# A change to a kernel

A Trainium2 kernel in raw Bass. Each change is traced through the code before it is run; then its result is given, and at the end why.

## The inputs

The reference program's inputs, by name, type and shape:

~~~text
L0_attn_x: float32 [8, 512, 128]
L0_attn_Wq: float32 [1024, 128]
L0_attn_Wk: float32 [1024, 128]
L0_attn_Wv: float32 [1024, 128]
L0_attn_Wo: float32 [128, 1024]
L0_attn_bo: float32 [128]
L0_attn_q_scale: float32 [16, 1, 64]
L0_attn_k_scale: float32 [16, 1, 64]
L0_ffn_proj_w: float32 [8, 128]
L0_ffn_proj_b: float32 [8]
L0_ffn_expert_bias: float32 [8]
L0_ffn_fc1_w: float32 [8, 256, 128]
L0_ffn_fc1_b: float32 [8, 256]
L0_ffn_fc2_w: float32 [8, 128, 256]
L0_ffn_fc2_b: float32 [8, 128]
L0_ffn_sh1_w: float32 [512, 128]
L0_ffn_sh1_b: float32 [512]
L0_ffn_sh2_w: float32 [128, 512]
L0_ffn_sh2_b: float32 [128]
L0_c: float32 [8, 128]
L0_wmod: float32 [128, 768]
~~~

## The kernel

This version passes the check below. Parts that the changes do not touch are left out, as marked.

~~~python
from contextlib import ExitStack
import concourse.bass as bass
from concourse import mybir
P = 128
ALU = mybir.AluOpType
ACT = mybir.ActivationFunctionType
AX = mybir.AxisListType
F32 = mybir.dt.float32
F32R = mybir.dt.float32r
I32 = mybir.dt.int32
U32 = mybir.dt.uint32
LN_EPS = 1e-5
# ... lines 13 to 20 left out
def after(engine, semaphore, value):
    if not (isinstance(value, int) and value <= 0):
        engine.wait_ge(semaphore, value)
def rsqrt_guess(nc, out, half, x, done):
    nc.vector.tensor_scalar(half, x, -0.5, None, ALU.mult)
    nc.vector.tensor_scalar(out.bitcast(I32), x.bitcast(I32), -0.5, RSQRT_MAGIC, ALU.mult, ALU.add).then_inc(done, 1)
def rsqrt_newton(nc, pool, out, half, tmp, c15, step, done):
    for k in range(3):
        if k:
            pool.wait_ge(step, done + 4 * k)
        nc.gpsimd.tensor_tensor(tmp, out, out, ALU.mult).then_inc(step, 1)
        pool.wait_ge(step, done + 4 * k + 1)
        nc.gpsimd.tensor_tensor(tmp, tmp, half, ALU.mult).then_inc(step, 1)
        pool.wait_ge(step, done + 4 * k + 2)
        nc.gpsimd.tensor_tensor(tmp, tmp, c15, ALU.add).then_inc(step, 1)
        pool.wait_ge(step, done + 4 * k + 3)
        nc.gpsimd.tensor_tensor(out, out, tmp, ALU.mult).then_inc(step, 1)
NEWTON_OPS = 12
def adaln_attention_moe(nc, x, Wq, Wk, Wv, Wo, bo, q_scale, k_scale, proj_w, proj_b, expert_bias,
                        fc1_w, fc1_b, fc2_w, fc2_b, sh1_w, sh1_b, sh2_w, sh2_b, c, wmod, out):
    B, N, C = x.shape
    H, DH = q_scale.shape[0], q_scale.shape[2]
    E, EH = fc1_b.shape
    SH = sh1_b.shape[0]
    NT = N // P
    HP = H // 2
# ... lines 47 to 53 left out
    with ExitStack() as whole:
        whole.enter_context(nc.allow_non_contiguous_dma(reason="a few small vectors go on partitions"))
        def alloc(scope):
            def sb(name, shape, dt=F32):
                return scope.enter_context(nc.sbuf_tensor(name, shape, dt))
            def pb(name, shape=(P, 512)):
                return scope.enter_context(nc.psum_tensor(name, list(shape), F32))
            def sem(name):
                return scope.enter_context(nc.semaphore(name))
            return sb, pb, sem
        sb, pb, sem = alloc(whole)
# ... lines 65 to 73 left out
        bank = [pb(f"bank{i}") for i in range(3)]
# ... lines 75 to 81 left out
        TILES = SH // P + E * (EH // P)
        SHT = SH // P
# ... lines 84 to 87 left out
        gate_rows = free[:, 0:E * N].rearrange("p (e n) -> p e n", e=E)
        y_sum, yT = free[:, E * N:(E + 1) * N], free[:, (E + 1) * N:(E + 2) * N]
# ... lines 90 to 95 left out
        def high_h2(q):
            cols = slice(q * N, (q + 1) * N)
            nc.scalar.activation(h2_h[:, cols], h2_all[:, cols], ACT.Copy).then_inc(s_h2h, 1)
        def low_h2(pool, q):
            pool.wait_ge(s_h2h, q + 1)
            cols = slice(q * N, (q + 1) * N)
            nc.gpsimd.tensor_tensor(h2_l[:, cols], h2_all[:, cols], h2_h[:, cols].bitcast(F32),
                                    ALU.subtract).then_inc(s_h2l, 1)
        with ExitStack() as scope:
# ... lines 105 to 139 left out
            def aggregate(dve, count):
# ... lines 141 to 144 left out
                nc.vector.tensor_scalar(var_eps[:], mean_var[:, :, 1], LN_EPS, None, ALU.add).then_inc(ve_done, 1)
                nc.vector.tensor_scalar(neg_mean[:], mean_var[:, :, 0], -1.0, None, ALU.mult).then_inc(nm_done, 1)
# ... lines 147 to 149 left out
            def inverse_std(pool, count):
# ... lines 151 to 154 left out
                nc.gpsimd.tensor_tensor(ln_shift[:], neg_mean[:], rstd[:], ALU.mult).then_inc(shift_done, 1)
# ... lines 156 to 162 left out
            with ExitStack() as scope0:
# ... lines 164 to 187 left out
                with nc.Block() as block:
                    @block.sync
                    def _(sp):
                        for n, w in enumerate((Wq, Wk, Wv)):
                            sp.dma_start(raw[:, n], w.rearrange("(r p) c -> p r c", p=P)).then_inc(s_w[n], 16)
                            if n == 0:
                                sp.dma_start(x1_all[:, 0:NT], x_tok[:, 0:NT]).then_inc(x0_in, 16)
                        sp.dma_start(raw_o[:], Wo).then_inc(s_w[3], 16)
                        sp.dma_start(bo_col[:], bo.rearrange("(c o) -> c o", o=1)).then_inc(s_small, 16)
                        sp.dma_start(sh2b_col[:], sh2_b.rearrange("(c o) -> c o", o=1)).then_inc(s_small, 16)
# ... lines 198 to 202 left out
                        sp.dma_start(projT[:], proj_w.rearrange("e c -> c e")).then_inc(s_small, 16)
                        sp.dma_start(projb_row[:], proj_b.partition_broadcast(P)).then_inc(s_small, 16)
                        sp.dma_start(ebias_row[:], expert_bias.partition_broadcast(P)).then_inc(s_small, 16)
                        sp.wait_ge(s_small, 9 * 16)
                        sp.dma_start(x1_all[:, NT:], x_tok[:, NT:]).then_inc(x_in, 16)
                    @block.gpsimd
                    def _(pool):
                        nc.gpsimd.memset(ident[:], 0.0).then_inc(s_ident, 1)
                        pool.wait_ge(s_ident, 1)
                        nc.gpsimd.affine_select(out=ident[:], in_=ident[:], compare_op=ALU.not_equal, fill=1.0,
                                                base=0, pattern=[[-1, P]], channel_multiplier=1).then_inc(s_ident, 1)
# ... lines 214 to 239 left out
                    def _(act):
# ... lines 241 to 244 left out
                        for j in range(8):
                            act.wait_ge(s_wt, j + 1)
                            nc.scalar.activation(weight_part((wqkv_h, wo_h), j // 2, j % 2), bank[j][:],
                                                 ACT.Copy).then_inc(s_wh, 1)
# ... lines 249 to 252 left out
                    def _(dve):
                        dve.wait_ge(s_exp, 1)
                        nc.vector.tensor_scalar(eT[:], eT[:], 1.0, None, ALU.add).then_inc(s_silu, 1)
# ... lines 256 to 258 left out
                        nc.vector.tensor_tensor(siluT[:], eT[:], cT[:], ALU.mult).then_inc(s_silu, 1)
# ... lines 260 to 273 left out
                        nc.vector.tensor_copy(mod_sb[:], bank[0][:, 0:6 * B]).then_inc(s_mc, 1)
# ... lines 275 to 279 left out
                        for k, v in enumerate((GA, GB)):
                            nc.vector.tensor_scalar(signT[:, k], mod_sb[:, v * B:(v + 1) * B], 0.0, 2.0,
                                                    ALU.is_ge, ALU.mult).then_inc(s_mc, 1)
                            nc.vector.scalar_tensor_tensor(out=clampT[:, k], in0=mod_sb[:, v * B:(v + 1) * B],
                                                           scalar=-1.0, in1=mod_sb[:, v * B:(v + 1) * B],
                                                           op0=ALU.mult, op1=ALU.max).then_inc(s_mc, 1)
# ... lines 286 to 288 left out
                        for k, v in enumerate((GA, GB)):
                            nc.vector.scalar_tensor_tensor(out=modT[:, v], in0=signT[:, k], scalar=-1.0,
                                                           in1=clampT[:, k], op0=ALU.add, op1=ALU.mult).then_inc(s_mc, 1)
# ... lines 292 to 295 left out
            hT_h = sb("hT_h", [P, N], F32R)
            hT_l = sb("hT_l", [P, N], F32R)
# ... lines 298 to 303 left out
            probs = sb("probs", [P, 4, N])
# ... lines 305 to 308 left out
            inv_row = sb("inv_row", [P, 2, N])
            oT = sb("oT", [P, N])
            oT_h = sb("oT_h", [P, HP, N], F32R)
            oT_l = sb("oT_l", [P, HP, N], F32R)
            h1_out = sb("h1_out", [P, N])
            m_out = sb("m_out", [P, N])
            mod1 = sb("mod1", [P, 2])
            mod2 = sb("mod2", [P, 4])
            S_BANK, O_BANK, PJ_BANK = bank[0:3], bank[5], bank[6]
            FRONT_BANKS = bank[0:7] + bank[0:1]
            XT_BANK = M_BANK = bank[7]
# ... lines 320 to 364 left out
            def over_batches(engine, batch):
                batch(0)
                with engine.Fori(1, LAST) as b:
                    batch(b)
                batch(LAST)
# ... lines 370 to 390 left out
            with nc.Block() as block:
                @block.sync
                def _(sp):
                    sp.wait_ge(av_step, NT * HP * B)
                    sp.dma_start(raw_up[:, 0:SHT], sh1_w.rearrange("(r p) c -> p r c", p=P)).then_inc(s_shared, 16)
                    sp.dma_start(raw_down[:, 0:SHT], sh2_w.rearrange("c (r h) -> c r h", h=P)).then_inc(s_shared, 16)
                    sp.dma_start(raw_up[:, SHT:], fc1_w.rearrange("e (r p) c -> p (e r) c", p=P)).then_inc(s_up, 16)
                    sp.dma_start(raw_down[:, SHT:].rearrange("p (e r) h -> p e (r h)", e=E),
                                 fc2_w.rearrange("e c h -> c e h")).then_inc(s_down, 16)
                @block.tensor
                def _(pe):
                    def project(w, hp, wb, t, front=None):
# ... lines 403 to 406 left out
                        cols = slice(hp % HP * P, (hp % HP + 1) * P)
                        toks = slice(t * P, (t + 1) * P)
                        nc.tensor.matmul(o, hT_h[:, toks], wqkv_h[:, :, cols], start=True, stop=False)
                        nc.tensor.matmul(o, hT_h[:, toks], wqkv_l[:, :, cols], start=False, stop=False)
                        nc.tensor.matmul(o, hT_l[:, toks], wqkv_h[:, :, cols], start=False,
# ... lines 412 to 424 left out
                    def scores(u, hp, pair):
# ... lines 426 to 429 left out
                        toks = slice(pair * P, (pair + 1) * P)
                        own = parts[:, hp % 2]
                        for q, k in ((QH, KH), (QH, KL), (QL, KH)):
                            for head in range(2):
                                rows = slice(head * DH, (head + 1) * DH)
                                last = nc.tensor.matmul(s_bank(hp, 2 * pair + head)[:], own[rows, q, toks], own[rows, k],
# ... lines 436 to 438 left out
                    def transpose_probs(u, pair):
# ... lines 440 to 443 left out
                        for head in range(2):
                            for j in range(NT):
                                for half in range(2):
                                    rows = slice(half * DH, (half + 1) * DH)
                                    at = (NT * head + j) * DH
                                    last = nc.tensor.transpose(T2[:, half, at:at + DH],
                                                               probs[rows, (2 * pair + head) % 4, j * P:(j + 1) * P],
                                                               ident[rows, rows])
# ... lines 452 to 460 left out
                    def weigh_values(u, hp, j):
# ... lines 462 to 465 left out
                        for head in range(2):
                            rows = slice(head * DH, (head + 1) * DH)
                            cols = slice(2 * P + head * DH, 2 * P + (head + 1) * DH)
                            last = nc.tensor.matmul(O_BANK[rows, :], qkv[:, hp % 4, j, cols],
# ... lines 470 to 495 left out
                    def router(b, *free):
# ... lines 497 to 499 left out
                        for t in range(NT):
                            last = nc.tensor.matmul(M_BANK[:, t * E:(t + 1) * E], m_out[:, t * P:(t + 1) * P], projT[:],
# ... lines 502 to 552 left out
                    def batch(b):
                        for hp in range(HP):
                            slot(b, hp)
# ... lines 556 to 561 left out
                    over_batches(pe, batch)
# ... lines 563 to 571 left out
                def _(act):
                    def copy_projection(w, hp, t, bank=PJ_BANK):
                        act.wait_ge(pj_ready, NT * w + t + 1)
                        after(act, av_step, NT * (w - 4) + t + 1)
                        nc.scalar.activation(qkv[:, hp % 4, t], bank[:, 0:3 * P], ACT.Copy).then_inc(pj_copied, 1)
# ... lines 577 to 579 left out
                    def high_q(w, hp):
                        act.wait_ge(qt_ready, w + 1)
                        after(act, s_ready, S_TILES * (w - 1))
                        nc.scalar.activation(parts[:, hp % 2, QH], XT_BANK[:], ACT.Copy,
                                             scale=qk_scale[:, hp % HP:hp % HP + 1]).then_inc(qh_done, 1)
                    def high_k(w, hp):
                        act.wait_ge(kt_ready, w + 1)
                        nc.scalar.activation(parts[:, hp % 2, KH], XT_BANK[:], ACT.Copy).then_inc(kh_done, 1)
# ... lines 588 to 594 left out
                    def copy_transposed(u, hp, pair):
                        act.wait_ge(t_ready, NT * u + pair + 1)
                        nc.scalar.activation(pair_tiles(hp, pair), t_pair, ACT.Copy).then_inc(t_act, 1)
                    def copy_inverse(u, hp):
                        act.wait_ge(r_ready, u + 1)
                        after(act, o_done, u - 1)
                        nc.scalar.activation(inv_row[:, hp % 2], XT_BANK[:], ACT.Copy).then_inc(r_copied, 1)
# ... lines 602 to 617 left out
                    def keep_h2(b):
                        act.wait_ge(h2_done, b + 1)
                        nc.scalar.activation(h2_all[:, bass.ts(b, N)], m_out[:], ACT.Copy).then_inc(h2_kept, 1)
# ... lines 621 to 650 left out
                    def batch(b):
                        for hp in range(HP):
                            slot(b, hp)
# ... lines 654 to 661 left out
                    over_batches(act, batch)
# ... lines 663 to 674 left out
                def _(dve):
# ... lines 676 to 685 left out
                    def low_q(w, hp):
                        dve.wait_ge(qh_done, w + 1)
                        nc.vector.scalar_tensor_tensor(out=parts[:, hp % 2, QL], in0=XT_BANK[:],
                                                       scalar=qk_scale[:, hp % HP:hp % HP + 1],
                                                       in1=parts[:, hp % 2, QH].bitcast(F32), op0=ALU.mult,
# ... lines 691 to 707 left out
                    def normalise(u, hp):
# ... lines 709 to 711 left out
                        nc.vector.tensor_tensor(oT[:], O_BANK[:], inv_row[:, hp % 2], ALU.mult).then_inc(o_done, 1)
                    def take_mod(dst, cols, b, done, free):
                        after(dve, *free)
                        for k, v in enumerate(cols):
                            last = nc.vector.tensor_copy(dst[:, k:k + 1], modT[:, v, bass.ts(b, 1)])
                        last.then_inc(done, 1)
                    def split_h1(b, t):
                        dve.wait_ge(h1_done, b + 1)
                        after(dve, pj_ready, NT * (HP * b - 1) + t + 1)
                        toks = slice(t * P, (t + 1) * P)
# ... lines 722 to 725 left out
                    def add_y(b, k):
# ... lines 727 to 731 left out
                        nc.vector.scalar_tensor_tensor(out=m_out[:], in0=M_BANK[:], scalar=mod2[:, 0:1], in1=m_out[:],
                                                       op0=ALU.mult, op1=ALU.add).then_inc(y_more, 1)
                    def residual(b):
                        dve.wait_ge(yT_ready, b + 1)
                        rows = x1_all[:, bass.ts(b, NT)]
                        nc.vector.tensor_tensor(rows, M_BANK[:].rearrange("p (t c) -> p t c", t=NT), rows,
                                                ALU.add).then_inc(x1_done, 1)
                    def logits(b):
                        dve.wait_ge(z_ready, b + 1)
                        rows = z_all[:, bass.ts(b, NT)]
                        nc.vector.tensor_tensor(rows, M_BANK[:, 0:NT * E].rearrange("p (t e) -> p t e", t=NT),
                                                projb_row[:].unsqueeze(1).to_broadcast([P, NT, E]), ALU.add).then_inc(z_done, 1)
# ... lines 744 to 754 left out
                    def norm_first(b, hp, pair):
                        rows = norm_of(b, hp)
                        if rows and pair == 1:
                            stats_there(dve, rows[1])
                        if not is_const(b, LAST) and (hp, pair) in ((5, 1), (5, 2), (5, 3), (6, 0)):
                            split_h1(b + 1, (pair - 1) % NT)
                    def norm_last(b, hp, pair):
                        rows = norm_of(b, hp)
                        if rows and pair == 0:
                            tile_stats(rows[0])
                            if hp == H1T_HP - 1:
                                take_mod(mod1, (CA, SA), b + 1, mod1_done, (h1_done, b + 1))
                        if rows and pair == 1:
                            aggregate(dve, rows[1])
                            guess_std(dve, rows[1])
# ... lines 770 to 798 left out
                    def batch(b):
                        for hp in range(HP):
                            slot(b, hp)
# ... lines 802 to 809 left out
                    over_batches(dve, batch)
# ... lines 811 to 823 left out
                def _(pool):
                    def square_projection(w, hp, t):
# ... lines 826 to 829 left out
                        nc.gpsimd.tensor_tensor(sq[:, t], qk, qk, ALU.mult).then_inc(sq_done, 1)
                    def normalise_qk(w, hp):
# ... lines 832 to 835 left out
                        for part in range(2):
                            rows = qkv[:, hp % 4, :, part * P:(part + 1) * P].rearrange("p t (n d) -> p t n d", d=DH)
                            by = scale[:, :, 2 * part:2 * part + 2].unsqueeze(3).to_broadcast([P, NT, 2, DH])
                            nc.gpsimd.tensor_tensor(rows, rows, by, ALU.mult).then_inc(qn_done, 1)
                    def widen(u, hp):
# ... lines 841 to 843 left out
                        nc.gpsimd.tensor_tensor(inv_wide[:], src.unsqueeze(3).to_broadcast([P, NT, 2, DH]),
                                                c1.unsqueeze(2).unsqueeze(3).to_broadcast([P, NT, 2, DH]),
                                                ALU.mult).then_inc(wide_done, 1)
                    def split_o(u, hp):
                        pool.wait_ge(o_done, u + 1)
                        nc.gpsimd.tensor_tensor(oT_h[:, hp % HP], oT[:], c1.to_broadcast([P, N]), ALU.mult).then_inc(oh_done, 1)
# ... lines 850 to 873 left out
                    def batch(b):
                        for hp in range(HP):
                            slot(b, hp)
# ... lines 877 to 879 left out
                    over_batches(pool, batch)
# ... lines 881 to 890 left out
        with ExitStack() as scope:
            sb, pb, sem = alloc(scope)
            ROUTE = TT * E
            SPAN = ROUTE // P
            assert ROUTE % P == 0 and P % E == 0
            up_h = sb("up_h", [P, TILES, P], F32R)
            up_l = sb("up_l", [P, TILES, P], F32R)
            down_h = sb("down_h", [P, TILES, P], F32R)
            down_l = sb("down_l", [P, TILES, P], F32R)
            up_bias = sb("up_bias", [P, TILES])
            SPANS = P // E
            PER_ROWS = 32 // E
            b2_span = sb("b2_span", [P, PER_ROWS, C])
            gatesT = sb("gatesT", [P, ROUTE])
            shared = h2_all
            act_out = sb("act_out", [P, 4, N])
            hid_h = sb("hid_h", [P, 4, N], F32R)
            hid_l = sb("hid_l", [P, 4, N], F32R)
# ... lines 909 to 911 left out
            scratch_rows = gate_scratch.rearrange("(t e) k -> e t k", e=E)
            with ExitStack() as scope2:
# ... lines 914 to 936 left out
                def rt_tile(name, shape=(P, TT, E), dt=F32):
# ... lines 938 to 951 left out
                rev = rt_tile("rev", (P, E))
                rev_i = rt_tile("rev_i", (P, E), I32)
                ones = rt_tile("ones", (P, ROUTE))
                apart = rt_tile("apart", (P, P), I32)
                span_of = rt_tile("span_of", (P, PER_ROWS), I32)
                own_span = rt_tile("own_span", (P, PER_ROWS))
# ... lines 958 to 974 left out
                ROUNDS = SHT - 1
                FREE_CHUNKS = 2
                assert SEARCHES % ROUNDS == 0 and SEARCHES // ROUNDS <= B - FREE_CHUNKS
                TOP = 2 * (SEARCHES - 1)
                assert TOP + 2 == BITS
                def by_place(tile):
                    return tile[:].rearrange("p h (t e) -> p t h e", e=E)
                def in_pairs(tile):
                    return tile[:].rearrange("p (t h) e -> p t h e", h=SPAN)
                def weight_group(j):
                    low, high, raw = (up_l, up_h, raw_up) if j % 2 == 0 else (down_l, down_h, raw_down)
                    k = 4 * (j // 2)
                    flat = [w[:, k:k + 4].rearrange("p r c -> p (r c)") for w in (low, high)]
                    return flat[0], flat[1], weight_full[:, j % 2], raw[:, k:k + 4]
                GROUPS, FIRST_GROUPS = 2 * TILES // 4, 2 * SHT // 4
                assert GROUPS - FIRST_GROUPS == B
                weight_full = sb("weight_full", [P, 2, N])
                def group_bank(j):
                    return bank[j] if j < FIRST_GROUPS else bank[3]
                LAG2 = 3
                TURN_BANK, FIN_BANK, STATE_BANK, COUNT_BANK = bank[4:8]
# ... lines 996 to 998 left out
                H2_BANK, Y2_BANK = bank[0:2], bank[2]
                def chunks(engine, chunk):
# ... lines 1001 to 1004 left out
                with nc.Block() as block:
                    @block.sync
                    def _(sp):
                        sp.dma_start(up_bias[:, 0:SHT], sh1_b.rearrange("(r p) -> p r", p=P)).then_inc(s_bias, 16)
                        sp.dma_start(up_bias[:, SHT:], fc1_b.rearrange("e (r p) -> p (e r)", p=P)).then_inc(s_bias, 16)
                        for t in range(SPANS):
                            sp.dma_start(b2_all[t * E:(t + 1) * E, :], fc2_b).then_inc(s_bias2, 16)
                        sp.wait_ge(s_bias, 32)
                        sp.wait_ge(s_bias2, 16 * SPANS)
                    @block.gpsimd
                    def _(pool):
                        nc.gpsimd.iota(rev_i[:], pattern=[[-1, E]], base=E, channel_multiplier=0).then_inc(consts, 1)
                        nc.gpsimd.memset(ones[:], 1.0).then_inc(consts, 1)
                        pool.wait_ge(consts, 2)
                        nc.gpsimd.affine_select(out=earlier[:], in_=ones[:, 0:P], compare_op=ALU.is_gt, fill=0.0,
                                                base=0, pattern=[[1, P]], channel_multiplier=-1).then_inc(consts, 1)
                        nc.gpsimd.iota(apart[:], pattern=[[1, P]], base=P, channel_multiplier=-1).then_inc(consts, 1)
                        nc.gpsimd.iota(span_of[:], pattern=[[-E, PER_ROWS]], base=P, channel_multiplier=1).then_inc(consts, 1)
# ... lines 1023 to 1026 left out
                        def chunk(c):
                            for k in range(SHT):
                                n = SHT * c + k
                                pool.wait_ge(hi2_done, n + 1)
                                nc.gpsimd.tensor_tensor(hid_l[:, k], act_out[:, k], hid_h[:, k].bitcast(F32),
# ... lines 1032 to 1039 left out
                        pool.wait_ge(s_bias2, 16 * SPANS)
                        for j in range(PER_ROWS):
                            last = nc.gpsimd.tensor_tensor(b2_span[:, j], b2_all[:], own_span[:, j:j + 1].to_broadcast([P, C]),
                                                           ALU.mult)
                        last.then_inc(b2_made, 1)
                    @block.tensor
                    def _(pe):
# ... lines 1047 to 1065 left out
                        def up(c, k):
                            after(pe, gelu2_done, SHT * c + k - 1)
                            if k == 0:
                                pe.wait_ge(s_h2l, c + 1)
                            cols = bass.ts(c, N)
                            nc.tensor.matmul(H2_BANK[k % 2][:], up_h[:, k], h2_h[:, cols], start=True, stop=False)
                            nc.tensor.matmul(H2_BANK[k % 2][:], up_l[:, k], h2_h[:, cols], start=False, stop=False)
                            nc.tensor.matmul(H2_BANK[k % 2][:], up_h[:, k], h2_l[:, cols], start=False,
                                             stop=True).then_inc(up2_ready, 1)
                        def down(c, k):
                            if k == 0:
                                after(pe, shared_kept, c)
                            pe.wait_ge(lo2_done, SHT * c + k + 1)
                            nc.tensor.matmul(Y2_BANK[:], down_h[:, k], hid_h[:, k], start=(k == 0), stop=False)
                            nc.tensor.matmul(Y2_BANK[:], down_l[:, k], hid_h[:, k], start=False, stop=False)
                            nc.tensor.matmul(Y2_BANK[:], down_h[:, k], hid_l[:, k], start=False,
                                             stop=(k == SHT - 1)).then_inc(down2_done, 1)
                        def chunk(c, first_count=None):
                            for k in range(SHT):
# ... lines 1085 to 1087 left out
                                if k >= LAG2:
                                    down(c, k - LAG2)
                                elif not first_chunk(c):
                                    down(c - 1, SHT + k - LAG2)
# ... lines 1092 to 1109 left out
                        for k in range(SHT - LAG2, SHT):
                            down(B - 1, k)
                    @block.scalar
                    def _(act):
                        nc.scalar.activation(t1[:], z_all[:], ACT.Exp, scale=-1.0).then_inc(s_sig, 1)
                        def high_group(j):
# ... lines 1116 to 1118 left out
                            nc.scalar.activation(full, group_bank(j)[:], ACT.Copy).then_inc(s_wh, 1)
                            nc.scalar.activation(hi, group_bank(j)[:], ACT.Copy).then_inc(s_wh, 1)
                        def keep(c):
                            act.wait_ge(down2_done, SHT * (c + 1))
                            nc.scalar.activation(shared[:, bass.ts(c, N)], Y2_BANK[:], ACT.Copy).then_inc(shared_kept, 1)
                        def chunk(c):
                            for k in range(SHT):
                                n = SHT * c + k
# ... lines 1127 to 1130 left out
                                nc.scalar.activation(act_out[:, k], H2_BANK[k % 2][:], ACT.Gelu,
# ... lines 1132 to 1134 left out
                                nc.scalar.activation(hid_h[:, k], act_out[:, k], ACT.Copy).then_inc(hi2_done, 1)
# ... lines 1136 to 1145 left out
                    def _(dve):
# ... lines 1147 to 1152 left out
                        def spread(row):
                            return row[:].unsqueeze(2).to_broadcast([P, TT, E])
# ... lines 1155 to 1162 left out
                        link(nc.vector.tensor_scalar(apart[:], apart[:], E - 1, None, ALU.bitwise_and))
                        link(nc.vector.tensor_scalar(same[:], apart[:], 0.0, None, ALU.is_equal))
                        link(nc.vector.tensor_tensor(earlier[:], earlier[:], same[:], ALU.mult))
                        link(nc.vector.tensor_scalar(span_of[:], span_of[:], E * (PER_ROWS - 1), None, ALU.bitwise_and))
                        nc.vector.tensor_scalar(own_span[:], span_of[:], float(E), None, ALU.is_lt).then_inc(spans_made, 1)
                        rev_all = rev[:].unsqueeze(1).to_broadcast([P, TT, E])
                        dve.wait_ge(s_sig, 1)
                        link(nc.vector.tensor_scalar(t1[:], t1[:], 1.0, None, ALU.add))
                        link(nc.vector.reciprocal(t1[:], t1[:]))
                        link(nc.vector.tensor_tensor(t1[:], t1[:], ebias_row[:].unsqueeze(1).to_broadcast([P, TT, E]), ALU.add))
# ... lines 1173 to 1175 left out
                        link(nc.vector.tensor_tensor(t1[:], t1[:], spread(m1), ALU.mult))
                        link(nc.vector.reduce_sum(m1[:], t1[:], AX.X))
                        link(nc.vector.reciprocal(m1[:], m1[:]))
                        link(nc.vector.tensor_tensor(prob[:], t1[:], spread(m1), ALU.mult))
                        def first_max(values, best, choice):
                            link(nc.vector.reduce_max(best[:], values[:], AX.X))
                            link(nc.vector.tensor_tensor(t2[:], values[:], spread(best), ALU.is_equal))
                            link(nc.vector.tensor_tensor(t2[:], t2[:], rev_all, ALU.mult))
# ... lines 1184 to 1186 left out
                        link(nc.vector.scalar_tensor_tensor(out=t1[:], in0=top1[:], scalar=-2.0, in1=prob[:],
                                                            op0=ALU.mult, op1=ALU.add))
                        first_max(t1, m2, top2)
                        link(nc.vector.tensor_tensor(den[:], m1[:], m2[:], ALU.add))
                        link(nc.vector.tensor_scalar(den[:], den[:], CLIP, None, ALU.max))
                        link(nc.vector.reciprocal(den[:], den[:]))
                        link(nc.vector.tensor_tensor(w1[:], m1[:], den[:], ALU.mult), wait=False)
                        link(nc.vector.tensor_tensor(w2[:], m2[:], den[:], ALU.mult))
                        link(nc.vector.tensor_tensor(t1[:], top1[:], spread(w1), ALU.mult), wait=False)
                        link(nc.vector.tensor_tensor(t2[:], top2[:], spread(w2), ALU.mult))
                        link(nc.vector.tensor_tensor(by_place(weight), in_pairs(t1), in_pairs(t2), ALU.add))
                        link(nc.vector.scalar_tensor_tensor(out=t1[:], in0=top1[:], scalar=-1.0, in1=top2[:],
                                                            op0=ALU.add, op1=ALU.add))
                        nc.vector.tensor_tensor(by_place(ranked), in_pairs(t1), by_place(weight), ALU.add).then_inc(routed, 1)
                        dve.wait_ge(turned, 2)
                        link(nc.vector.tensor_copy(rankedT[:], rankedT_ps))
                        def search(m):
                            for j in range(3):
                                last = nc.vector.tensor_scalar((passed, equal, run)[j][:], rankedT[:], cand_u[:, j:j + 1].bitcast(F32), None,
                                                               ALU.is_ge, ALU.add, accum_out=part_count[:, j:j + 1])
                            last.then_inc(count_in, 1)
                            dve.wait_ge(count_out, m + 1)
                            nc.vector.tensor_scalar(enough[:], COUNT_BANK[:, 0:3], float(CAP), None, ALU.is_ge, ALU.add,
                                                    accum_out=digits).then_inc(thr, 1)
                            dve.wait_ge(thr, 5 * m + 1)
                            nc.vector.tensor_scalar(inc_u[:], digits, float(2 ** (TOP - 2 * m)), None,
                                                    ALU.mult).then_inc(thr, 1)
                            dve.wait_ge(thr, 5 * m + 2)
                            if m < SEARCHES - 1:
                                nc.vector.tensor_tensor(cand_u[:], less_u, inc_u[:].to_broadcast([P, 3]), ALU.bitwise_or)
                            nc.vector.tensor_tensor(thr_u, thr_u, inc_u[:], ALU.bitwise_or).then_inc(thr, 1)
                            nc.vector.tensor_scalar(digit_u[:], digit_u[:], 2, None, ALU.logical_shift_right).then_inc(thr, 1)
                            dve.wait_ge(thr, 5 * m + 4)
                            nc.vector.tensor_tensor(less_u, thr_u.to_broadcast([P, 3]), digit_u[:], ALU.bitwise_or).then_inc(thr, 1)
                            dve.wait_ge(thr, 5 * m + 5)
                        for m in range(SEARCHES):
                            search(m)
                        limit = thr_u.bitcast(F32)
                        link(nc.vector.tensor_scalar(passed[:], rankedT[:], limit, None, ALU.is_gt, ALU.add,
                                                     accum_out=in_part[:, 0:1]), wait=False)
                        link(nc.vector.tensor_scalar(equal[:], rankedT[:], limit, None, ALU.is_equal, ALU.add,
                                                     accum_out=in_part[:, 1:2]))
                        nc.vector.tensor_tensor_scan(run[:], ones[:], equal[:], 0.0, ALU.mult, ALU.add).then_inc(fin_in, 1)
                        dve.wait_ge(fin_out, 1)
                        link(nc.vector.tensor_scalar(room[:], FIN_BANK[:, 0:1], -1.0, float(CAP), ALU.mult, ALU.add))
                        link(nc.vector.tensor_tensor(room[:], room[:], FIN_BANK[:, 3:4], ALU.subtract))
                        link(nc.vector.scalar_tensor_tensor(out=run[:], in0=run[:], scalar=room[:], in1=equal[:],
                                                            op0=ALU.is_le, op1=ALU.mult))
                        link(nc.vector.tensor_tensor(run[:], run[:], passed[:], ALU.add))
                        nc.vector.tensor_tensor(gatesT[:], run[:], probT_ps, ALU.mult).then_inc(gT2_copied, 1)
# ... lines 1237 to 1256 stand in the diff
            down_done = sem("down_done")
            mod3_done = sem("mod3_done")
            yc_done = sem("yc_done")
            z3_ready = sem("z3_ready")
            out_done = sem("out_done")
            stored = sem("stored")
            def over_all(engine, batch):
# ... lines 1264 to 1275 stand in the diff
                @block.sync
                def _(sp):
                    def store(b):
                        sp.wait_ge(out_done, b + 1)
# ... lines 1280 to 1286 stand in the diff
                        for e in range(E):
                            if e == E // 2 and store_too:
                                store(b - 2)
                            load_gates(b, e)
                    sp.wait_ge(gT2_copied, 1)
                    sp.dma_start(gate_scratch, gatesT[:]).then_inc(gT2_out, 16)
                    sp.wait_ge(gT2_out, 16)
                    load_gates(0, 0)
                    for e in range(1, E):
                        load_gates(0, e)
                    batch(1, False)
                    with sp.Fori(2, B) as b:
                        batch(b)
                    store(B - 2)
                    store(B - 1)
                    sp.wait_ge(stored, 16 * B)
                @block.tensor
                def _(pe):
                    def up(b, k):
                        after(pe, gelu_done, ET * b + k - 3)
                        cols = bass.ts(b, N)
                        o, w = H_BANK[k % 4][:], SHT + k
# ... lines 1309 to 1332 stand in the diff
                        pe.wait_ge(yc_done, b + 1)
                        after(pe, out_done, b)
# ... lines 1335 to 1369 stand in the diff
                                             bias=mod3[:, 1:2]).then_inc(yc_done, 1)
                    def batch(b):
# ... lines 1372 to 1378 stand in the diff
                                high(b, k - 1)
                            elif not none_before(b):
                                high(b - 1, ET - 1)
                            if k == 6 and not none_before(b):
                                take_sum(b - 1)
                    over_all(act, batch)
                    high(B - 1, ET - 1)
                    take_sum(B - 1)
                @block.vector
# ... lines 1388 to 1405 stand in the diff
                            last = nc.vector.tensor_copy(mod3[:, j:j + 1], modT[:, v, bass.ts(b, 1)])
                        last.then_inc(mod3_done, 1)
                    def add_residual(b):
                        dve.wait_ge(z3_ready, b + 1)
# ... lines 1410 to 1439 stand in the diff
                def _(pool):
# ... lines 1441 to 1447 stand in the diff
        "L0_attn_k_scale", "L0_ffn_proj_w", "L0_ffn_proj_b", "L0_ffn_expert_bias", "L0_ffn_fc1_w", "L0_ffn_fc1_b",
        "L0_ffn_fc2_w", "L0_ffn_fc2_b", "L0_ffn_sh1_w", "L0_ffn_sh1_b", "L0_ffn_sh2_w", "L0_ffn_sh2_b", "L0_c",
        "L0_wmod"]
def kernel(**inputs):
    import numpy as np
    import concourse.bacc as bacc
    from concourse.bass_utils import run_bass_kernel_spmd
    nc = bacc.Bacc("TRN2", target_bir_lowering=False, num_devices=1)
    arrays, args = {}, []
    for name in _INS:
        a = np.ascontiguousarray(inputs[name])
        arrays[f"in_{name}"] = a
        args.append(nc.dram_tensor(f"in_{name}", a.shape, mybir.dt.from_np(a.dtype), kind="ExternalInput").ap())
    shape = arrays["in_L0_attn_x"].shape
    args.append(nc.dram_tensor("out_0", shape, F32, kind="ExternalOutput").ap())
    adaln_attention_moe(nc, *args)
    r = run_bass_kernel_spmd(nc, [arrays], core_ids=[0])
    return r.results[0]["out_0"]
~~~

## The check

Each version is built for the chip and then run in the instruction-level simulator with its race detector on. The run must end, and the outputs must be finite and agree with the reference within bounds. A version can fail by a data race, a semaphore race, a deadlock, NaN or inf, wrong values, a read of memory that it has not written, or a refusal by the build. The simulator fills memory that was never written with NaN and refuses most reads of bytes that still belong to an earlier tile.

## Change 1, to the kernel above

~~~diff
--- before.py
+++ after.py
@@ -1237,20 +1237,22 @@
             sb, pb, sem = alloc(scope)
             ET = TILES - SHT
             LAG = 4
-            gated = sb("gated", [P, 4, N])
+            weighed = sb("weighed", [P, 2, N])
             mod3 = sb("mod3", [P, 2])
             H_BANK, Y_BANKS, Z_BANK = bank[0:4], [y[:] for y in bank[4:6]], bank[6]
-            BIAS_BANKS = [y[:] for y in bank[4:8]]
+            BIAS_BANKS = [y[:] for y in bank[6:8]]
             BIAS_SETS = B // len(BIAS_BANKS)
-            assert SPANS == 2 * B and len(BIAS_BANKS) * PER_ROWS == SPANS and BIAS_SETS * 2 == PER_ROWS == 4
+            assert SPANS == 2 * B and PER_ROWS == 4 and BIAS_SETS == LAG == 4
+            def bias_batch(part, g):
+                return 4 * (part % 2) + 2 * g + part // 2
             gT2_out = sem("gT2_out")
             bias_ready = sem("bias_ready")
             bias_added = sem("bias_added")
             rows_in = [sem(f"rows_in{e}") for e in range(E)]
-            ysum_done = sem("ysum_done")
+            sum_done = sem("sum_done")
             up_ready = sem("up_ready")
             gelu_done = sem("gelu_done")
-            gated_done = sem("gated_done")
+            mul_done = sem("mul_done")
             hi_done = sem("hi_done")
             lo_even = sem("lo_even")
             lo_odd = sem("lo_odd")
@@ -1264,12 +1266,6 @@
                 batch(0)
                 with engine.Fori(1, B) as b:
                     batch(b)
-            def over_pairs(engine, batch):
-                batch(0, 0)
-                batch(1, 1)
-                with engine.Fori(1, B // 2) as h:
-                    for parity in range(2):
-                        batch(2 * h + parity, parity)
             def none_before(b):
                 return isinstance(b, int) and b == 0
             with nc.Block() as block:
@@ -1280,7 +1276,7 @@
                         sp.dma_start(out_tok[bass.ds(b, 1)].rearrange("o p t c -> p (o t) c"),
                                      x1_all[:, bass.ts(b, NT)]).then_inc(stored, 16)
                     def load_gates(b, e):
-                        after(sp, gated_done, ET * (b - 1) + 2 * (e + 1))
+                        after(sp, mul_done, E * (b - 1) + e + 1)
                         sp.dma_start(gate_rows[:, e].rearrange("p (t k) -> p t k", t=NT // SPAN),
                                      scratch_rows[e, bass.ts(b, NT // SPAN)].partition_broadcast(P)).then_inc(rows_in[e], 16)
                     def batch(b, store_too=True):
@@ -1309,24 +1305,23 @@
                         nc.tensor.matmul(o, up_h[:, w], h2_h[:, cols], start=True, stop=False)
                         nc.tensor.matmul(o, up_l[:, w], h2_h[:, cols], start=False, stop=False)
                         nc.tensor.matmul(o, up_h[:, w], h2_l[:, cols], start=False, stop=True).then_inc(up_ready, 1)
-                    def down(b, parity, k):
-                        if k == 0:
-                            if none_before(b):
-                                pe.wait_ge(bias_added, B)
-                            after(pe, ysum_done, b - 1)
+                    def down(b, k):
+                        if k % 2 == 0:
+                            after(pe, mul_done, E * b + k // 2 - 1)
                         pe.wait_ge((lo_even, lo_odd)[k % 2], ET // 2 * b + k // 2 + 1)
-                        w, out = SHT + k, Y_BANKS[parity]
-                        nc.tensor.matmul(out, down_h[:, w], hid_h[:, k % 4], start=(k == 0), stop=False)
+                        w, out = SHT + k, Y_BANKS[k // 2 % 2]
+                        nc.tensor.matmul(out, down_h[:, w], hid_h[:, k % 4], start=(k % 2 == 0), stop=False)
                         nc.tensor.matmul(out, down_l[:, w], hid_h[:, k % 4], start=False, stop=False)
                         nc.tensor.matmul(out, down_h[:, w], hid_l[:, k % 4], start=False,
-                                         stop=(k == ET - 1)).then_inc(down_done, 1)
+                                         stop=(k % 2 == 1)).then_inc(down_done, 1)
                     def expert_biases(part):
                         after(pe, bias_added, len(BIAS_BANKS) * part)
                         for half in range(2):
                             for g in range(len(BIAS_BANKS)):
-                                rows = slice(32 * g, 32 * (g + 1))
+                                span = 2 * bias_batch(part, g) + half
+                                rows = slice(32 * (span // PER_ROWS), 32 * (span // PER_ROWS + 1))
                                 last = nc.tensor.matmul(BIAS_BANKS[g][:, half * ROUTE:(half + 1) * ROUTE],
-                                                        b2_span[rows, 2 * part + half], gatesT[rows, :],
+                                                        b2_span[rows, span % PER_ROWS], gatesT[rows, :],
                                                         start=True, stop=True)
                         last.then_inc(bias_ready, 1)
                     def back_to_tokens(b):
@@ -1335,35 +1330,32 @@
                         for t in range(NT):
                             last = nc.tensor.transpose(Z_BANK[:, t * P:(t + 1) * P], yT[:, t * P:(t + 1) * P], ident[:])
                         last.then_inc(z3_ready, 1)
-                    def batch(b, parity):
+                    def batch(b):
                         for k in range(ET):
-                            if k == LAG - 1 and not none_before(b):
-                                down(b - 1, 1 - parity, ET - 1)
+                            if none_before(b) and k < BIAS_SETS:
+                                expert_biases(k)
                             up(b, k)
                             if k >= LAG:
-                                down(b, parity, k - LAG)
-                            elif k < LAG - 1 and not none_before(b):
-                                down(b - 1, 1 - parity, ET + k - LAG)
-                            if none_before(b) and k == LAG - 1:
-                                expert_biases(1)
+                                down(b, k - LAG)
+                            elif not none_before(b):
+                                down(b - 1, ET + k - LAG)
                             if k == 8 and not none_before(b):
                                 back_to_tokens(b - 1)
                     pe.wait_ge(gT2_copied, 1)
                     pe.wait_ge(b2_made, 1)
-                    expert_biases(0)
-                    over_pairs(pe, batch)
+                    over_all(pe, batch)
                     for k in range(ET - LAG, ET):
-                        down(B - 1, (B - 1) % 2, k)
+                        down(B - 1, k)
                     back_to_tokens(B - 1)
                 @block.scalar
                 def _(act):
                     def high(b, k):
                         n = ET * b + k
-                        act.wait_ge(gated_done, n + 1)
+                        act.wait_ge(gelu_done, n + 1)
                         after(act, down_done, n - 3)
-                        nc.scalar.activation(hid_h[:, k % 4], gated[:, k % 4], ACT.Copy).then_inc(hi_done, 1)
+                        nc.scalar.activation(hid_h[:, k % 4], act_out[:, k % 4], ACT.Copy).then_inc(hi_done, 1)
                     def take_sum(b):
-                        act.wait_ge(ysum_done, b + 1)
+                        act.wait_ge(sum_done, E * (b + 1))
                         act.wait_ge(mod3_done, b + 1)
                         after(act, z3_ready, b)
                         nc.scalar.activation(yT[:], y_sum[:], ACT.Identity, scale=mod3[:, 0:1],
@@ -1372,7 +1364,7 @@
                         for k in range(ET):
                             n = ET * b + k
                             act.wait_ge(up_ready, n + 1)
-                            after(act, gated_done, n - 3)
+                            after(act, (lo_even, lo_odd)[k % 2], ET // 2 * b + k // 2 - 1)
                             nc.scalar.activation(act_out[:, k % 4], H_BANK[k % 4][:], ACT.Gelu,
                                                  bias=up_bias[:, SHT + k:SHT + k + 1]).then_inc(gelu_done, 1)
                             if k >= 1:
@@ -1388,18 +1380,27 @@
                 def _(dve):
                     def low(b, k):
                         dve.wait_ge(hi_done, ET * b + k + 1)
-                        nc.vector.tensor_tensor(hid_l[:, k % 4], gated[:, k % 4], hid_h[:, k % 4].bitcast(F32),
+                        nc.vector.tensor_tensor(hid_l[:, k % 4], act_out[:, k % 4], hid_h[:, k % 4].bitcast(F32),
                                                 ALU.subtract).then_inc(lo_odd, 1)
                     def add_biases(part):
                         dve.wait_ge(bias_ready, part + 1)
                         for g in range(len(BIAS_BANKS)):
-                            cols = slice((BIAS_SETS * g + part) * N, (BIAS_SETS * g + part + 1) * N)
+                            cols = slice(bias_batch(part, g) * N, (bias_batch(part, g) + 1) * N)
                             nc.vector.tensor_tensor(shared[:, cols], BIAS_BANKS[g], shared[:, cols],
                                                     ALU.add).then_inc(bias_added, 1)
-                    def add_shared(b, parity):
-                        dve.wait_ge(down_done, ET * (b + 1))
-                        after(dve, yc_done, b)
-                        nc.vector.tensor_tensor(y_sum[:], Y_BANKS[parity], shared[:, bass.ts(b, N)], ALU.add).then_inc(ysum_done, 1)
+                    def weigh(b, e):
+                        dve.wait_ge(rows_in[e], 16 * (b + 1))
+                        dve.wait_ge(down_done, ET * b + 2 * e + 2)
+                        after(dve, sum_done, E * b + e - 1)
+                        nc.vector.tensor_tensor(weighed[:, e % 2], Y_BANKS[e % 2], gate_rows[:, e],
+                                                ALU.mult).then_inc(mul_done, 1)
+                    def add_up(b, e):
+                        if e == 0:
+                            after(dve, yc_done, b)
+                        dve.wait_ge(mul_done, E * b + e + 1)
+                        after(dve, sum_done, E * b + e)
+                        base = y_sum if e else shared[:, bass.ts(b, N)]
+                        nc.vector.tensor_tensor(y_sum, weighed[:, e % 2], base, ALU.add).then_inc(sum_done, 1)
                     def take_mod3(b):
                         after(dve, yc_done, b)
                         for j, v in enumerate((GB, GB_B2)):
@@ -1410,30 +1411,26 @@
                         rows = x1_all[:, bass.ts(b, NT)]
                         nc.vector.tensor_tensor(rows, Z_BANK[:].rearrange("p (t c) -> p t c", t=NT), rows,
                                                 ALU.add).then_inc(out_done, 1)
-                    def batch(b, parity):
+                    def batch(b):
                         for k in range(ET):
-                            n = ET * b + k
-                            if k % 2 == 0:
-                                dve.wait_ge(rows_in[k // 2], 16 * (b + 1))
-                            if k == LAG - 1 and not none_before(b):
-                                add_shared(b - 1, 1 - parity)
-                            dve.wait_ge(gelu_done, n + 1)
-                            after(dve, (lo_even, lo_odd)[k % 2], ET // 2 * b + k // 2 - 1)
-                            nc.vector.tensor_tensor(gated[:, k % 4], gate_rows[:, k // 2], act_out[:, k % 4],
-                                                    ALU.mult).then_inc(gated_done, 1)
-                            if k % 2 == 0 and k > 0:
-                                low(b, k - 1)
-                            elif k == 0 and not none_before(b):
-                                low(b - 1, ET - 1)
+                            owner_of = (b, (k - LAG) // 2) if k >= LAG else (b - 1, (ET + k - LAG) // 2)
+                            due = k % 2 == 1 and (k >= LAG or not none_before(b))
+                            if due:
+                                weigh(*owner_of)
+                            if k % 2 == 1:
+                                low(b, k)
+                            if due:
+                                add_up(*owner_of)
                             if k == LAG and not none_before(b):
                                 take_mod3(b - 1)
                             if k == 10 and not none_before(b):
                                 add_residual(b - 1)
                     for part in range(BIAS_SETS):
                         add_biases(part)
-                    over_pairs(dve, batch)
-                    low(B - 1, ET - 1)
-                    add_shared(B - 1, (B - 1) % 2)
+                    over_all(dve, batch)
+                    for e in range(E - LAG // 2, E):
+                        weigh(B - 1, e)
+                        add_up(B - 1, e)
                     take_mod3(B - 1)
                     add_residual(B - 1)
                 @block.gpsimd
@@ -1441,7 +1438,7 @@
                     def batch(b):
                         for k in range(0, ET, 2):
                             pool.wait_ge(hi_done, ET * b + k + 1)
-                            nc.gpsimd.tensor_tensor(hid_l[:, k % 4], gated[:, k % 4], hid_h[:, k % 4].bitcast(F32),
+                            nc.gpsimd.tensor_tensor(hid_l[:, k % 4], act_out[:, k % 4], hid_h[:, k % 4].bitcast(F32),
                                                     ALU.subtract).then_inc(lo_even, 1)
                     over_all(pool, batch)
 _INS = ["L0_attn_x", "L0_attn_Wq", "L0_attn_Wk", "L0_attn_Wv", "L0_attn_Wo", "L0_attn_bo", "L0_attn_q_scale",
~~~

### Trace

1. Hunks in order.
 - Buffers: `gated` [P,4,N] becomes `weighed` [P,2,N]. `BIAS_BANKS` becomes banks 6 and 7, with a new `bias_batch`. `ysum_done` and `gated_done` become `sum_done` and `mul_done`.
 - `over_pairs` goes.
 - SP: `load_gates` waits on `mul_done`.
 - PE: `down` makes one PSUM group per expert in `Y_BANKS[k // 2 % 2]`; `expert_biases` and `batch` are rearranged.
 - ACT: `high` copies `act_out`; `take_sum` waits on `sum_done`; Gelu waits on the lo semaphores.
 - DVE: `low` reads `act_out`; `add_biases` has new columns; `weigh` and `add_up` replace the gate product and `add_shared`; tails change.
 - Pool: `low` reads `act_out`.

2. Constants. `PER_ROWS = 32 // E` equal to 4 gives E=8. `SPANS` is 16, so B=8. `GROUPS - FIRST_GROUPS == B` gives ET=16, two k per expert. `half * ROUTE` fills one N, and `ROUTE = TT * E`; with NT tiles per batch and N=512, ROUTE is 256. `BIAS_SETS = 8 // 2` is 4 and LAG is 4, so the new assertion holds. SBUF growth is negative.

3. Bias mapping. `4 * (part % 2) + 2 * g + part // 2` gives part 0: batches 0,2; part 1: 4,6; part 2: 1,3; part 3: 5,7. Every batch occurs once. Before, bank g, part, half meant span 4g+2part+half at rows 32g, so span s sits at rows 32*(s//4), index s%4, and batch is s//2. The new `span = 2 * bias_batch(part, g) + half` follows that: batch 6 gives spans 12,13, rows 96, indexes 0,1. `add_biases` uses the same batch for its columns.

4. Do two row tiles meet in one bank? The Trainium skill's PSUM page says different row tiles must not write one bank at once. Part 0: g=0 uses rows 0 into bank 6, g=1 rows 32 into bank 7. Part 1 uses rows 64 and 96 in the same banks, but after `after(pe, bias_added, len(BIAS_BANKS) * part)` = 2, so after both reads. Both halves of a bank share a row tile in every part. `start=True` on the second half clears bits, not data, and nothing accumulates there. Closed.

5. Bias handshake. PE at batch 0 issues `expert_biases(0)`, up 0, `expert_biases(1)`, up 1, and so on to k=3. DVE begins with `add_biases` 0 to 3, each waiting `bias_ready` part+1. Up 0 to 3 need no Gelu completion. No cycle.

6. The removed `pe.wait_ge(bias_added, B)` also ordered the DVE's write of `shared` before its read. Does `add_up(b, 0)` now read stale `shared`? It first waits `mul_done` at 8b+1, incremented by `weigh(b, 0)`, a later DVE instruction than every `add_biases`. The skill's PSUM page states that the VectorE queue is strict FIFO, and its VectorE page reports that an intervening op or a semaphore removes the stale read; both stand between here. The kernel's `cand_u` write rests on the next instruction's `thr` increment in the same manner. Bank 6 is later `Z_BANK`; its first transpose waits `yc_done`, which follows `sum_done` of still later DVE work. Banks 4 and 5 no longer carry biases, so `down(0, 0)` has nothing there to wait for.

7. `down` and `weigh`. Expert e uses Y bank e%2. At k even, `mul_done` >= 8b+e-1 means `weigh` of e-2 is done: e=2, b=0 waits 1; b=1, e=0 waits 7, that is weigh(0,6). Start is at even k, stop at odd k, so each group starts afresh. `weigh` waits `down_done` 16b+2e+2, both halves of e. PE meanwhile writes only the other Y bank. One PSUM operand, one SBUF operand: legal for the DVE.

8. `weighed[:, e % 2]` and `y_sum`. `weigh` waits `sum_done` 8b+e-1, that is add_up(e-2) finished. `add_up` waits `mul_done` 8b+e+1 and `sum_done` 8b+e, so the running total is ordered. At e=0 it takes `shared` as base and waits `yc_done` b, which means `take_sum(b-1)` has read `y_sum`. `take_sum` waits 8(b+1). The base is never missing. Each of these two semaphores has only the DVE as incrementer.

9. `act_out` slot reuse. Gelu n waits the parity semaphore at 8b + k//2 - 1. For b=1, k=0 this is 7 even lows, so k=12 of batch 0, which is n-4. That low waited for `hi_done`, so `high(n-4)` has also read the slot. For b=0, k=5 the wait is 1, low 1. `hid_h` waits `down_done` n-3, and down n-4 waited its low, so both readers are past. `hid_l` is written only after `hi_done` n+1, which lies behind the same down. Closed.

10. Gate rows. `load_gates(b, e)` waits 8(b-1)+e+1, completion of weigh(b-1,e), the last reader. `weigh` waits `rows_in[e]` at 16(b+1). A semaphore per expert and no two loads of one expert in flight: full counts are unambiguous.

11. Can DVE order deadlock? Batch 0: DVE k=1 and 3 do lows only. At k=5 `weigh(0, 0)` needs down 1, which PE issues after up 5; down 1 needs low 1, done. Then low 5 needs high 5, on ACT after Gelu 6; Gelu 6 needs up 6, issued after down 1, and low 2 on Pool. High 5 needs down_done 2. Met. k=7: weigh 1 needs down 3, which needs low 3, done; high 7 needs down_done 4. k=15: weigh 5 needs down 11, needing low 11 and mul_done 4 for e=5's downs; both earlier.

12. Boundary. Low (b,15) at DVE k=15 needs high(b,15), which ACT issues after Gelu (b+1,0). That needs up (b+1,0), issued after down (b,11), and even low 12 on Pool. Met. Next batch: k=1 weighs e=6 after down 13, k=3 e=7 after down 15; high(b,3) needs `down_done` 16b, met by down 15. `take_mod3` is at k=4.

13. Suspicion: DVE k=5 stops in `add_up(b, 0)` on `yc_done` b while ACT waits on the DVE. ACT reaches `take_sum(b-1)` at k=6 after Gelu 6 and high 5. Gelu 6 needs even low 2; high 5 needs down 1; `sum_done` 8b and `mod3_done` b were met at DVE k=3 and 4. Nothing behind DVE k=5 is needed. PE's `back_to_tokens` at k=8 and DVE's residual at k=10 follow. SP's store(b-2) before load e=4 needs out_done b-1, produced in batch b-1. No cycle.

14. End. DVE k=15 of batch 7 needs high 15, issued by ACT after its loop, with down_done 124, which is down 11. PE's tail downs 12 to 15 need mul_done 61 and 62: weighs 4 and 5, done in the loop. `range(E - LAG // 2, E)` adds e=6,7, giving `sum_done` 64. `take_mod3(7)` and the residual follow.

15. Arithmetic and names. The gate is per token column, broadcast over partitions, so multiplying after the down product is the same sum. fc2 biases stay gated through `gatesT`. With B=8 each counter loop is covered once. No printed use of a removed name remains in the changed block.

16. Weighing. No certain fault was found. The riskiest access is the read of `shared` in `add_up` without a `bias_added` wait; `dve.wait_ge(mul_done, E * b + e + 1)` closes it through in-order DVE completion. The forecast is a pass, with residual risk in how strictly that ordering is checked.

Verdict before the run: it passes the check (chance of passing: 86 in 100).

### Result

The version passed the check. It also gave the right result on a Trainium2 chip.

## Why change 1 passed

A near version deadlocked:

~~~text
DeadlockException: Deadlock detected!
simulate(): machine quiescent with 59 timeline(s) still parked — deadlock:
  core 0 I-10218: parked on SemWait { wait: SyncWait { sync_type: semaphore, id: 210, ant_name: Some("mul_done"), wait_mode: sem_ge_imm, wait_value: Some(1), wait_reg: None }, receive_overhead_ns: 0 }
  core 0 I-10351: parked on SemWait { wait: SyncWait { sync_type: semaphore, id: 198, ant_name: Some("bias_added"), wait_mode: sem_ge_imm, wait_value: Some(4), wait_reg: None }, receive_overhead_ns: 29 }
[cut]
~~~

From that version to this one:

~~~diff
--- before.py
+++ after.py
@@ -1416,6 +1416,4 @@
                             owner_of = (b, (k - LAG) // 2) if k >= LAG else (b - 1, (ET + k - LAG) // 2)
                             due = k % 2 == 1 and (k >= LAG or not none_before(b))
-                            if none_before(b) and k % 2 == 1 and k < 2 * BIAS_SETS:
-                                add_biases(k // 2)
                             if due:
                                 weigh(*owner_of)
@@ -1428,4 +1426,6 @@
                             if k == 10 and not none_before(b):
                                 add_residual(b - 1)
+                    for part in range(BIAS_SETS):
+                        add_biases(part)
                     over_all(dve, batch)
                     for e in range(E - LAG // 2, E):
~~~

A place easily broken is the handshake over bias banks 6 and 7. PE runs `expert_biases(k)` before `up(0, k)` for k = 0 to 3, and part 2 waits `bias_added` at 2*2 = 4. Here `for part in range(BIAS_SETS): add_biases(part)` stands before `over_all(dve, batch)`. Part 1 is thus added on `bias_ready` 2 alone, with no wait on ACT.

The near version called `add_biases(k // 2)` inside the loop at odd k. At k=1 the DVE added part 0 and then ran `low(0, 1)`, which waits `hi_done` 2. ACT issues that `high` only after the Gelu of k=2, which needs `up_ready` 3. PE issues `up(0, 2)` behind `expert_biases(2)`, and that waits `bias_added` 4. The second pair of increments comes from `add_biases(1)` at DVE k=3, behind the stuck `low`. That is a cycle.

The message's I-10351, `bias_added` at 4, fits this PE wait. I-10218, `mul_done` at 1, is likely SP's `load_gates(1, 0)`, a victim, since no `weigh` ran. The rule comes from the code: each engine passes its waits in program order. The later code keeps `bias_added` independent of `hi_done`.

The trace in hindsight. Step 5 decided it: "DVE begins with `add_biases` 0 to 3, each waiting `bias_ready` part+1" is the order whose loss deadlocked the near version, though the step did not trace the alternative. Recounted and sound: the batch mapping (step 3), `down_done` 124 (step 14), and 61 and 62 for the tail.

Step 16 claims more than is stated in "closes it through in-order DVE completion": the skill pages state a strict FIFO queue, and the VectorE page says an intervening DVE op or a semaphore removes the stale read; `weigh` lies between. It also names the `shared` read as the riskiest access and not the bias handshake, which the near run shows to deadlock when the `add_biases` calls are moved.

The pass settles the checker's view of the `shared` read; the chip run gave the right result as well.

To carry over. When a bank handshake between PE and DVE is interleaved into a software pipeline, follow each wait through the third engine (here ACT's `high` lagging Gelu by one) and check that the freeing increment does not sit behind a wait that needs the later matmul.
